# A change to a kernel

A Trainium2 kernel in raw Bass. Each change is traced through the code before it is run; then its result is given, and at the end why.

## The inputs

From the reference program:

~~~python
kernel_name = 'mk_conv_attn_hybrid_d2_conv_nchw512_r4_80571e'
~~~

The reference program's inputs, by name, type and shape:

~~~text
x: float32 [8, 128, 32, 32]
L0_conv_w_proj: float32 [128, 384]
L0_conv_b_proj: float32 [384]
L0_conv_w_out: float32 [128, 128]
L0_conv_b_out: float32 [128]
L1_attn_Wq: float32 [128, 128]
L1_attn_Wk: float32 [128, 128]
L1_attn_Wv: float32 [128, 128]
L1_ffn_Wr: float32 [128, 8]
L1_ffn_br: float32 [8]
L1_ffn_W1: float32 [8, 128, 512]
L1_ffn_b1: float32 [8, 512]
L1_ffn_W2: float32 [8, 512, 128]
L1_ffn_b2: float32 [8, 128]
~~~

## The kernel

This version passes the check below. Parts that the changes do not touch are left out, as marked.

~~~python
import concourse.bass as bass
from concourse import mybir
from contextlib import ExitStack
F32 = mybir.dt.float32
BF16 = mybir.dt.bfloat16
I32 = mybir.dt.int32
U32 = mybir.dt.uint32
ALU = mybir.AluOpType
ACT = mybir.ActivationFunctionType
AX = mybir.AxisListType
B, C, N = 8, 128, 1024
HEADS, DH = 8, 16
G = 2
HG = HEADS // G
GROWS = HG * DH
P = 128
KT = N // P
HALF = N // 2
TILES = B * KT
QK_SCALE = DH ** -0.5
Q_THRESH, K_THRESH, V_THRESH, MASK_THRESH = 0.25, 0.25, 0.3, 0.1
LN_EPS = 1e-5
E, HID = 8, 512
HC = HID // P
PORTIONS = (6, 2)
assert sum(PORTIONS) == B
SLOTS = sum(n * KT + E - 1 for n in PORTIONS)
SECOND = PORTIONS[0] * KT + E - 1
def portion(h):
    tiles = PORTIONS[h] * KT
    return PORTIONS[h], tiles, sum(PORTIONS[:h]) * KT, tiles + E - 1, h * SECOND
PARTS = 3
RUN_A = (0, 0, 3)
RUNS_B = [(0, 1, 2), (0, 2, 1)]
A, BB = 0, 64
RUN_ROWS = DH * 3
MROWS = 2
STEPS = UNITS = B * G
QB = HG * KT // 2
STACK_BUFS, TWIN_BUFS = 3, 2
STACK_DMAS, TWIN_DMAS = 9, 6
LEAD_DMAS = 4
BLOCKS = 2 * KT
S_BANKS, M_BANKS = 4, 3
S_KINDS = ("score", "proj", "v", "bias", "back", "mturn", "out")
M_KINDS = ("max", "oturn")
PROBS = 4
COPY_AT = (KT, 0)
AHEAD_FIRST, AHEAD_MAX = 22, 26
OUTS = 4
ROUNDS = ((0, 4), (1, 5), (2, 0), (3, 1), (4, 2), (5, 3))
def side_jobs(s):
    b, g = s // G, s % G
    jobs = [(10 if g == 0 else 26 - BLOCKS, "oturn", (s, 0))]
    if s:
        jobs.append((2, "oturn", (s - 1, 1)))
    for n in (0, 1):
        q = 2 * s + 1 + n
        if q < 2 * UNITS:
            jobs.append((5 if q == 1 else 4 + 8 * n, "mturn", (q,)))
    if g == 0:
        if b + 1 < B:
            jobs += [(at, "proj", (b + 1, n)) for n, at in enumerate((0, 1, 3, 5))]
        if b:
            jobs += [(6, "back", (b - 1, 1)), (8, "out", (b - 1, 2)), (9, "out", (b - 1, 3))]
        else:
            jobs.append((7, "bias", ()))
    else:
        if b + 1 < B:
            jobs += [(6, "v", (b + 1, 0)), (8, "v", (b + 1, 1))]
        jobs += [(13, "back", (b, 0)), (14, "out", (b, 0)), (15, "out", (b, 1))]
    return jobs
def job_order():
    placed = []
    def put(at, kind, args):
        placed.append((at, len(placed), kind, args))
    m = AHEAD_FIRST
    for t in range(STEPS * BLOCKS):
        maxima = min(2, 2 * UNITS * QB - m)
        put(10 * t, "block", (t // BLOCKS, t % BLOCKS, m, maxima))
        put(10 * t + 12, "pv", (t // BLOCKS, t % BLOCKS))
        m += maxima
        if t % 2 and m < 2 * t + 2 + AHEAD_MAX and maxima:
            for n in range(2):
                put(10 * t + 7, "solo", (m + n,))
            m += 2
    for s in range(STEPS):
        for at, kind, args in side_jobs(s):
            t = s * BLOCKS + at
            put(10 * t + 4, kind, args)
            if kind == "out":
                put(10 * t + 23, "stats", args)
                put(10 * t + 42, "aggr", args)
    t = 10 * STEPS * BLOCKS + 20
    for n, (kind, args) in enumerate([("oturn", (STEPS - 1, 1)), ("back", (B - 1, 1)),
                                      ("out", (B - 1, 2)), ("out", (B - 1, 3)), ("stats", (B - 1, 2)),
                                      ("stats", (B - 1, 3)), ("aggr", (B - 1, 2)), ("aggr", (B - 1, 3))]):
        put(t + n + 30, kind, args)
    placed.sort(key=lambda j: j[:2])
    first = [("proj", (0, n)) for n in range(4)] + [("v", (0, n)) for n in range(2)]
    first += [("solo", (n,)) for n in range(QB + 1)] + [("mturn", (0,))]
    first += [("solo", (n,)) for n in range(QB + 1, AHEAD_FIRST)]
    return first + [j[2:] for j in placed]
def halves(job):
    kind, args = job
    if kind == "solo":
        return [(("max", (args[0], tile)), tile, 1) for tile in range(2)]
    if kind != "block":
        return []
    s, j, m, maxima = args
    met, out = set(), []
    for pair in ROUNDS:
        for tile, n in enumerate(pair):
            use = ("score", (s, 4 * j + n)) if n < HG else ("max", (m + n - HG, tile))
            if n < HG + maxima:
                out.append((use, tile, int(n >= HG or use in met)))
            met.add(use)
    return out
def filled_by(job):
    kind, args = job
    return [job] if kind in S_KINDS + M_KINDS else [use for use, _, last in halves(job) if last]
def begun_by(job):
    kind, args = job
    return [job] if kind in S_KINDS + M_KINDS else [use for use, _, last in halves(job) if use[0] == "max" or not last]
ORDER = job_order()
USES = [use for job in ORDER for use in begun_by(job)]
S_USE = {use: n for n, use in enumerate(u for u in USES if u[0] in S_KINDS)}
M_USE = {use: n for n, use in enumerate(u for u in USES if u[0] in M_KINDS)}
def fill_counts():
    counts, so_far = {}, {}
    for job in ORDER:
        tiles = {use: tile for use, tile, last in halves(job) if last}
        for use in filled_by(job):
            by = (use[0] in S_KINDS, tiles.get(use, 0))
            so_far[by] = so_far.get(by, 0) + 1
            counts[use] = by[1], so_far[by]
    return counts
FILL = fill_counts()
def last_maxima(q):
    last = {}
    for m in range(QB * q, QB * (q + 1)):
        for half in range(2):
            n = M_USE["max", (m, half)]
            last[n % M_BANKS] = max(last.get(n % M_BANKS, (0,)), (n, ("max", (m, half))))
    return [use for _, use in sorted(last.values())]
def stack_dmas(u):
    return STACK_DMAS * (u // STACK_BUFS + 1) - (LEAD_DMAS if u % STACK_BUFS == 0 else 0)
def twin_dmas(u):
    return TWIN_DMAS * (u // TWIN_BUFS + 1) - (LEAD_DMAS if u % TWIN_BUFS == 0 else 0)
def proj_place(n):
    return 1 - n // 2, n % 2
def attention_kernel(nc, sb, psum, sem, x, w_proj, b_proj, w_out, b_out, t_all, mv, ident, identb, parts_dram):
# ... lines 153 to 163 left out
    rest = sb("rest", [P, HALF], F32)
# ... lines 165 to 169 left out
    v_sb = [sb(f"v_sb{i}", [P, KT, HEADS, 32], F32) for i in range(2)]
    probs = sb("probs", [P, PROBS, HG, HALF], F32)
# ... lines 172 to 183 left out
    acc = psum("acc", [P, HALF], F32)
# ... lines 185 to 212 left out
    s_pv = sem("s_pv")
# ... lines 214 to 217 left out
    N_CONST = 4
    PARTS_DMAS = 2 * G
    PUT_DMAS = (2, 3, 2)
    def wait_filled(eng, use):
        by, count = FILL[use]
        eng.wait_ge((s_fill if use[0] in S_KINDS else m_fill)[by], count)
    def wait_taken(eng, use):
        if use[0] in S_KINDS:
            n = S_USE[use]
            eng.wait_ge(s_empty[n % S_BANKS], n // S_BANKS + 1)
        else:
            n = M_USE[use]
            eng.wait_ge(m_empty[n % M_BANKS], n // M_BANKS + 1)
    def block_parts(n):
        s, half = proj_place(n)
        cols = slice(half * HALF, (half + 1) * HALF)
        return full[s][half], [parts[s][:, c if s == 0 else PARTS - 1 - c, cols] for c in range(PARTS)]
    RUNS_AT_A = [(A, *RUN_A)]
    RUNS_AT_B = [(BB, *RUNS_B[0]), (BB + 2 * DH, *RUNS_B[1])]
    RUNS_TWIN = [(0, *RUNS_B[0]), (2 * DH, *RUNS_B[1])]
    def load_q(eng, dst, b, g, runs, halves, done):
        for row, cq, _, n in runs:
            for half in halves:
                eng.dma_start(dst[row:row + n * DH, half, :, :],
                              parts_dram[b % 2, 0, g, cq:cq + n].rearrange("c (d h) n -> (c d) h n", d=DH)
                              [:, :, half * HALF:(half + 1) * HALF]).then_inc(done, 16)
    def load_k(eng, dst, b, g, runs, done, keys=N):
        for row, _, ck, n in runs:
            eng.dma_start(dst[row:row + n * DH, :, :],
                          parts_dram[b % 2, 1, g, ck:ck + n].rearrange("c (d h) n -> (c d) h n", d=DH)
                          [:, :, 0:keys]).then_inc(done, 16)
    with nc.Block() as block:
        @block.sync
        def _(sp):
            def put(b, s, g, c0, n, cols, done):
                sp.dma_start(parts_dram[b % 2, s, g, c0:c0 + n].rearrange("c r n -> r c n")[:, :, cols],
                             parts[s][g * GROWS:(g + 1) * GROWS, c0:c0 + n, cols]).then_inc(done, 16)
            def put_parts(b):
                sp.wait_ge(s_split, b * 4 + 4)
                for s in (1, 0):
                    for g in range(G):
                        put(b, s, g, 0, PARTS, slice(0, N), s_parts)
                sp.wait_ge(s_parts, b * (16 * PARTS_DMAS))
            def load_stack(u):
                i, b, g = u % STACK_BUFS, u // G, u % G
                if u >= STACK_BUFS:
                    wait_filled(sp, ("score", (u - STACK_BUFS, 4 * BLOCKS - 1)))
                else:
                    sp.wait_ge(s_ones, u + 1)
                load_k(sp, stack_k[i], b, g, RUNS_AT_B + RUNS_AT_A, s_stack[i])
                load_q(sp, stack_q[i], b, g, RUNS_AT_B + RUNS_AT_A, (0, 1), s_stack[i])
            def load_twin(u):
                i, b, g = u % TWIN_BUFS, u // G, u % G
                if u >= TWIN_BUFS:
                    wait_filled(sp, ("max", (2 * QB * (u - TWIN_BUFS + 1) - 1, 0)))
                load_k(sp, twin_k[i], b, g, RUNS_TWIN, s_twin[i], HALF)
                load_q(sp, twin_q[i], b, g, RUNS_TWIN, (0, 1), s_twin[i])
            def put_max_rows(q):
                u, half = q // 2, q % 2
                wait_taken(sp, ("mturn", (q,)))
                for r in range(MROWS):
                    sp.dma_start(stack_q[u % STACK_BUFS][RUN_ROWS + r:RUN_ROWS + r + 1, half, :, :]
                                 .rearrange("r h (k n) -> r (h k) n", n=P),
                                 m_rows[half][r * QB:(r + 1) * QB, :]).then_inc(s_mrow[half], 16)
# ... lines 282 to 336 left out
        def _(pool):
# ... lines 338 to 343 left out
            def ones_rows(i):
                pool.memset(stack_k[i][32:64, :, :], 1.0).then_inc(s_ones, 1)
            def max_parts(q):
                i = q % 2
                pool.wait_ge(s_least, q + 1)
                if q >= 2:
                    wait_filled(pool, ("mturn", (q - 2,)))
                pool.tensor_copy(m_parts[i][:, 0, :], neg_max[i][:, :]).then_inc(s_mcast, 1)
                pool.wait_ge(s_mcast, q + 1)
                pool.tensor_tensor(m_parts[i][:, 1, :], neg_max[i][:, :], m_parts[i][:, 0, :],
                                   ALU.subtract).then_inc(s_mp, 1)
            def split(b, n):
                src, part = block_parts(n)
                done = 3 * (4 * (b - 1) + n)
                if n == 0:
                    if b == 1:
                        for i, count in enumerate(PUT_DMAS):
                            pool.wait_ge(s_put[i], 16 * count)
                    else:
                        pool.wait_ge(s_parts, (b - 1) * (16 * PARTS_DMAS))
                wait_taken(pool, ("proj", (b, n)))
                pool.tensor_copy(part[0], src[:, :]).then_inc(s_chain, 1)
                pool.wait_ge(s_chain, done + 1)
                pool.wait_ge(s_split, b * 4 + n)
                pool.tensor_tensor(rest[:, :], src[:, :], part[0], ALU.subtract).then_inc(s_chain, 1)
                pool.wait_ge(s_chain, done + 2)
                pool.tensor_copy(part[1], rest[:, :]).then_inc(s_chain, 1)
                pool.wait_ge(s_chain, done + 3)
                pool.tensor_tensor(part[2], rest[:, :], part[1], ALU.subtract).then_inc(s_split, 1)
            pool.wait_ge(s_const, 2)
            ones_rows(0)
            pool.wait_ge(s_ones, 1)
            pool.wait_ge(s_split, 4)
            for i in range(2):
                pool.memset(v_sb[i][:, :, :, DH:32], 1.0).then_inc(s_const, 1)
            pool.wait_ge(s_const, N_CONST)
            for i in range(1, STACK_BUFS):
# ... lines 381 to 399 left out
        def _(pe):
            def free_bank(use):
                if use[0] in S_KINDS:
                    n = S_USE[use]
                    if n >= S_BANKS:
                        pe.wait_ge(s_empty[n % S_BANKS], n // S_BANKS)
                    return ring[n % S_BANKS]
                n = M_USE[use]
                if n >= M_BANKS:
                    pe.wait_ge(m_empty[n % M_BANKS], n // M_BANKS)
                return slot[n % M_BANKS]
            def unit_ready(q, k):
                u = q // 2
                if q == 0 and k == 0:
                    pe.wait_ge(s_lead, 2 * LEAD_DMAS * 16)
                elif k == 0 and (q % 2 == 0 or q == 1):
                    pe.wait_ge(s_stack[u % STACK_BUFS], 16 * stack_dmas(u))
                    pe.wait_ge(s_twin[u % TWIN_BUFS], 16 * twin_dmas(u))
            def maximum(out, m, half):
                q, k = m // QB, m % QB
                u, qhalf, h, qt = q // 2, q % 2, k // (KT // 2), k % (KT // 2)
                cols = slice(qt * P, (qt + 1) * P)
                if half:
                    rows = slice(BB, BB + RUN_ROWS)
                    return pe.matmul(out[:, :], stack_q[u % STACK_BUFS][rows, qhalf, h, cols],
                                     stack_k[u % STACK_BUFS][rows, h, HALF:N], start=True, stop=True)
                return pe.matmul(out[:, :], twin_q[u % TWIN_BUFS][:, qhalf, h, cols],
                                 twin_k[u % TWIN_BUFS][:, h, :], start=True, stop=True)
            def score(out, s, i, base, start):
                j, h = i // HG, i % HG
                half, kt = j // KT, j % KT
                rows = slice(base, base + RUN_ROWS + (MROWS if base == A else 0))
                return pe.matmul(out[:, :], stack_k[s % STACK_BUFS][rows, h, kt * P:(kt + 1) * P],
                                 stack_q[s % STACK_BUFS][rows, half, h, :], start=start, stop=not start)
            begun = [0, 0]
            first = {}
            def rounds(job):
                if job[0] == "block":
                    s, j = job[1][:2]
                    if j % KT == 0:
                        half = j // KT
                        if half == 0:
                            pe.wait_ge(s_stack[s % STACK_BUFS], 16 * stack_dmas(s))
                        pe.wait_ge(s_mrow[half], (s + 1) * (16 * MROWS))
                for use, tile, last in halves(job):
                    kind, args = use
                    if kind == "max":
                        unit_ready(args[0] // QB, args[0] % QB)
                        maximum(free_bank(use), *args).then_inc(m_fill[tile], 1)
                    elif not last:
                        score(free_bank(use), *args, (A, BB)[tile], True).then_inc(s_begun[tile], 1)
                        begun[tile] += 1
                        first[use] = s_begun[tile], begun[tile]
                    else:
                        pe.wait_ge(*first[use])
                        out = ring[S_USE[use] % S_BANKS]
                        score(out, *args, (A, BB)[tile], False).then_inc(s_fill[tile], 1)
            def pv(s, j):
                half, kt = j // KT, j % KT
                for h in range(HG):
                    wait_taken(pe, ("score", (s, 4 * j + h)))
                if kt == 0:
                    if s or half:
                        pe.wait_ge(s_osb, 2 * s + half)
                    if s % G == 0 and half == 0:
                        for n in range(2):
                            wait_taken(pe, ("v", (s // G, n)))
                for h in range(HG):
                    mm = pe.matmul(acc[32 * h:32 * h + 32, :], v_sb[s // G % 2][:, kt, s % G * HG + h, :],
                                   probs[:, j % PROBS, h, :], start=(kt == 0), stop=(kt == KT - 1))
                mm.then_inc(s_pv, 1)
            pe.wait_ge(s_const, 1)
            for n in range(12):
                pe.transpose(acc[:, n % 4 * P:(n % 4 + 1) * P], ident[:, :], ident[:, :])
            for job in ORDER:
                kind, args = job
                if kind in ("stats", "aggr"):
                    continue
                if kind in ("block", "solo"):
                    rounds(job)
                    continue
                if kind == "pv":
                    pv(*args)
                    continue
                if job == ("mturn", (0,)):
                    pe.wait_ge(s_const, N_CONST)
                if kind == "oturn":
                    s, half = args
                    pe.wait_ge(s_osb, 2 * s + half + 1)
                if kind == "mturn":
                    pe.wait_ge(s_mp, args[0] + 1)
                out = free_bank(job)
                if kind == "mturn":
                    pe.matmul(out[0:MROWS * QB, 0:P], m_parts[args[0] % 2][:, :, :].rearrange("p r k -> p (r k)"),
                              identb[:, :], start=True, stop=True).then_inc(s_fill[0], 1)
                elif kind == "proj":
                    b, n = args
                    s, half = proj_place(n)
                    if n == 0:
                        pe.wait_ge(s_x[b % 2], 16 * (b // 2 + 1))
                    if b == 0:
                        pe.wait_ge(s_perm, 1 if s else 2)
                    pe.matmul(out[:, :], w_qk[s][:, :], xp[b % 2][:, half * HALF:(half + 1) * HALF],
                              start=True, stop=True).then_inc(s_fill[0], 1)
                elif kind == "v":
                    b, half = args
                    w_v = w_all[:, :].rearrange("c (h t d) -> c h t d", t=3, d=DH)[:, :, 2, :]
                    for k in range(KT // 2):
                        tok = half * HALF + k * P
                        mm = pe.matmul(out[:, k * P:(k + 1) * P].rearrange("p (h d) -> p h d", d=DH),
                                       xp[b % 2][:, tok:tok + P], w_v, start=True, stop=True)
                    mm.then_inc(s_fill[0], 1)
                elif kind == "bias":
                    pe.wait_ge(s_wo, 48)
                    pe.matmul(out[:, 0:1], w_o[:, :], b_v[:, :], start=True, stop=True).then_inc(s_fill[0], 1)
                elif kind == "oturn":
                    s, half = args
                    for q in range(KT // 2):
                        mm = pe.transpose(out[:, q * P:(q + 1) * P], o_sb[:, half, q * P:(q + 1) * P], ident[:, :])
                    mm.then_inc(m_fill[0], 1)
                elif kind == "back":
                    b, half = args
                    wait_taken(pe, ("oturn", (2 * b, half)))
                    wait_taken(pe, ("oturn", (2 * b + 1, half)))
                    for q in range(KT // 2):
                        mm = pe.transpose(out[:, q * P:(q + 1) * P], o_t[:, half * (KT // 2) + q, :], ident[:, :])
                    mm.then_inc(s_fill[0], 1)
                elif kind == "out":
                    b, k = args
# ... lines 529 to 531 left out
                    for q in range(2):
                        tok = (2 * k + q) * P
                        dst = out[:, q * C:(q + 1) * C]
                        pe.matmul(dst, o_n[:, k // 2, tok % HALF:tok % HALF + P], w_o[:, :], start=True, stop=False)
                        mm = pe.matmul(dst, xr[:, tok:tok + P], ident[:, :], start=False, stop=True)
                    mm.then_inc(s_fill[0], 1)
        @block.scalar
        def _(act):
            def copy_out(s, half):
                act.wait_ge(s_pv, s * BLOCKS + (half + 1) * KT)
                if s:
                    wait_filled(act, ("oturn", (s - 1, half)))
                act.activation(o_sb[:, half, :], acc[:, :], ACT.Copy).then_inc(s_osb, 1)
            def exp(use):
                s, i = use[1]
                j, h, n = i // HG, i % HG, S_USE[use]
                if h == 0 and s * BLOCKS + j >= PROBS:
                    act.wait_ge(s_pv, s * BLOCKS + j - PROBS + 1)
                if h == 0 and s == 0 and j < PROBS:
                    act.wait_ge(s_split, 4)
                wait_filled(act, use)
                act.activation(probs[:, j % PROBS, h, :], ring[n % S_BANKS][:, :],
                               ACT.Exp).then_inc(s_empty[n % S_BANKS], 1)
            act.wait_ge(s_const, 1)
            act.activation(scratch[:, :], ident[:, 0:1], ACT.Exp)
            act.wait_ge(s_w, 16)
            for s in (1, 0):
                act.activation(w_qk[s][:, :].rearrange("c (g d h) -> c g h d", g=G, d=DH),
                               w_all[:, :].rearrange("c (g h t d) -> c t g h d", g=G, h=HG, t=3)[:, s],
                               ACT.Copy).then_inc(s_perm, 1)
            for job in ORDER:
                kind, args = job
                if kind == "block":
                    for use in filled_by(job):
                        if use[0] == "score":
                            exp(use)
                    s, j = args[:2]
                    if j == COPY_AT[0]:
                        copy_out(s, 0)
                    if j == COPY_AT[1] and s:
                        copy_out(s - 1, 1)
                    continue
                if kind not in S_KINDS:
                    continue
                if job == ("back", (B - 1, 1)):
                    copy_out(STEPS - 1, 1)
                use, n = job, S_USE[job]
                ps, emptied = ring[n % S_BANKS], s_empty[n % S_BANKS]
                if kind == "mturn":
                    q, = args
                    if q >= 2:
                        act.wait_ge(s_mrow[q % 2], q // 2 * (16 * MROWS))
                    wait_filled(act, use)
                    act.activation(m_rows[q % 2][:, :], ps[0:MROWS * QB, 0:P], ACT.Copy).then_inc(emptied, 1)
                elif kind == "proj":
                    b, k = args
                    s, half = proj_place(k)
                    if b:
                        act.wait_ge(s_split, 4 if b == 1 else (b - 1) * 4 + k + 1)
                    wait_filled(act, use)
                    if b == 0 and half == 0:
                        act.wait_ge(*((s_b[1], 16 * G) if s else (s_bq, 1)))
                    bias, scale = (b_q if s == 0 else b_qk[1])[:, 0:1], QK_SCALE if s == 0 else 1.0
                    made = act.activation(full[s][half][:, :], ps[:, :], ACT.Identity, bias=bias, scale=scale)
                    if b == 0:
                        made = act.activation(block_parts(k)[1][0], ps[:, :], ACT.Identity, bias=bias, scale=scale)
                    made.then_inc(emptied, 1)
                elif kind == "v":
                    b, half = args
                    if b >= 2:
                        act.wait_ge(s_pv, (b - 1) * G * BLOCKS)
                    wait_filled(act, use)
                    act.activation(v_sb[b % 2][:, half * (KT // 2):(half + 1) * (KT // 2), :, 0:DH]
# ... lines 605 to 627 left out
        def _(dve):
            def maximum(use):
                m, half = use[1]
                q, k = m // QB, m % QB
                n = M_USE[use]
                if q >= 2 and k == 0:
                    dve.wait_ge(s_mp, q - 1)
                wait_filled(dve, use)
                dve.tensor_reduce(neg_half[q % 2][:, half, k:k + 1], slot[n % M_BANKS][:, :], AX.X, ALU.max,
                                  negate=True).then_inc(m_empty[n % M_BANKS], 1)
            def least(q):
                for use in last_maxima(q):
                    wait_taken(dve, use)
                dve.tensor_tensor(neg_max[q % 2][:, :], neg_half[q % 2][:, 0, :], neg_half[q % 2][:, 1, :],
                                  ALU.min).then_inc(s_least, 1)
            dve.wait_ge(s_b[0], 16 * G)
            dve.tensor_scalar(b_q[:, :], b_qk[0][:, :], QK_SCALE, None, ALU.mult).then_inc(s_bq, 1)
            for n in range(4):
                src, part = block_parts(n)
                wait_taken(dve, ("proj", (0, n)))
                dve.tensor_tensor(probs[:, n, 0, :], src[:, :], part[0], ALU.subtract).then_inc(s_early, 1)
                dve.wait_ge(s_early, 2 * n + 1)
                dve.tensor_copy(part[1], probs[:, n, 0, :]).then_inc(s_early, 1)
            dve.wait_ge(s_early, 8)
            for n in range(4):
                _, part = block_parts(n)
                dve.tensor_tensor(part[2], probs[:, n, 0, :], part[1], ALU.subtract).then_inc(s_split, 1)
            for job in ORDER:
                kind, args = job
                if kind in ("block", "solo"):
                    for use in filled_by(job):
                        if use[0] == "max":
                            maximum(use)
                            q = use[1][0] // QB
                            if use == last_maxima(q)[-1]:
                                least(q)
                elif kind == "oturn":
                    s, half = args
                    b, g = s // G, s % G
                    use, n = job, M_USE[job]
                    heads = slot[n % M_BANKS][:, :].rearrange("p (k h d) -> p k h d", h=HG, d=32)
                    if b and g == 0:
                        wait_filled(dve, ("back", (b - 1, half)))
                    wait_filled(dve, use)
                    dve.reciprocal(inv[half][:, :, :], heads[:, :, :, DH]).then_inc(s_inv, 1)
                    dve.wait_ge(s_inv, 2 * s + half + 1)
                    dve.tensor_tensor(o_t[:, half * (KT // 2):(half + 1) * (KT // 2), g * GROWS:(g + 1) * GROWS]
                                      .rearrange("p k (h d) -> p k h d", d=DH), heads[:, :, :, 0:DH],
                                      inv[half][:, :, :].unsqueeze(3).broadcast_to([P, KT // 2, HG, DH]),
                                      ALU.mult).then_inc(m_empty[n % M_BANKS], 1)
                elif kind == "stats":
# ... lines 679 to 691 left out
def tile_of(ap, n):
    return ap[:, bass.ds(n, 1), :].rearrange("p a s -> p (a s)")
def variances(dve, mv, std, h, s_var):
    _, HT, T0, _, _ = portion(h)
    dve.tensor_scalar(std[:, :], mv[:, T0:T0 + HT, 1], LN_EPS, None, ALU.add).then_inc(s_var, 1)
def roots(act, std, s_var, s_std):
    act.wait_ge(s_var, 1)
    act.activation(std[:, :], std[:, :], ACT.Sqrt).then_inc(s_std, 1)
def inverses(dve, std, rstd, s_std, s_rstd):
    dve.wait_ge(s_std, 1)
    dve.reciprocal(rstd[:, :], std[:, :]).then_inc(s_rstd, 1)
def normalise(eng, out, t_all, mv, rstd, h, n):
    _, _, T0, _, _ = portion(h)
    return eng.tensor_scalar(out, tile_of(t_all, n + T0), mv[:, bass.ds(n + T0, 1), 0],
                             rstd[:, bass.ds(n, 1)], ALU.subtract, ALU.mult)
BANKS = 8
MASKS = [(m, lo, min(lo + HALF, N)) for m in range(KT) for lo in range(m * P, N, HALF)]
TURN_SPIKE = [("turn", (j,)) for j in range(2)] + [("spike", (s, half)) for s in range(2) for half in range(2)]
SPIKE_V = [("spike_v", (j,)) for j in range(2)]
COUNT = [("count", (j,)) for j in range(4)]
MASK = [("mask", m) for m in MASKS]
SPIKE_FIRST = TURN_SPIKE + SPIKE_V
SPIKE_BODY = MASK + TURN_SPIKE + COUNT + SPIKE_V
SPIKE_LAST = MASK + COUNT
assert len(SPIKE_FIRST) == BANKS and len(SPIKE_BODY) % BANKS == 0
def has_diagonal(args):
    m, lo, _ = args
    return lo == m * P
def spike_use(b, n):
    return n % BANKS, b * (len(SPIKE_BODY) // BANKS) + (BANKS + n) // BANKS
def spike_kernel(nc, sb, psum, sem, h, w_t, wq, wk, wv, t_all, mv, stats, mv_batch, mv_b, ident, sync_too, gpsimd_too):
# ... lines 723 to 745 left out
    with nc.Block() as block:
        @block.sync
        def _(sp):
            if h == 0:
                for n, w in enumerate((wq, wk, wv)):
                    sp.dma_start(w_raw[:, n, :], w).then_inc(s_w, 16)
            sync_too(sp)
        @block.gpsimd
        def _(pool):
            pool.memset(causal[:, :], 1.0).then_inc(s_c, 1)
            pool.wait_ge(s_c, 1)
            pool.affine_select(out=causal[:, :], in_=causal[:, :], compare_op=ALU.is_ge, fill=0.0, base=0,
                               pattern=[[1, P]], channel_multiplier=-1).then_inc(s_c, 1)
            gpsimd_too(pool)
            if h == 0:
                pool.wait_ge(s_rstd, 1)
                for b in range(1, HB):
                    pool.wait_ge(s_fill, 2 if b == 1 else (b - 2) * len(SPIKE_BODY) + BANKS + len(MASKS) + 2)
                    for k in range(KT):
                        normalise(pool, z[:, k, :], t_all, mv, rstd, h, b * KT + k).then_inc(s_z, 1)
        @block.tensor
        def _(pe):
            if h == 0:
                pe.wait_ge(s_w, 48)
                for n in range(3):
                    mm = pe.transpose(bank[0][:, n * C:(n + 1) * C], w_raw[:, n, :], ident[:, :])
                mm.then_inc(s_wt, 1)
                pe.wait_ge(s_wc, 1)
            def use(b, n, kind, args, tiles):
# ... lines 775 to 805 left out
                elif kind == "count":
                    for q in range(2):
                        l = args[0] * 2 + q
                        for m in range(l + 1):
                            mm = pe.matmul(out[:, q * C:(q + 1) * C], mask[:, m, l * P:(l + 1) * P],
                                           spikes_v[:, m, :], start=(m == 0), stop=(m == l))
                mm.then_inc(s_fill, 1)
            for n, (kind, args) in enumerate(SPIKE_FIRST):
                use(0, n - BANKS, kind, args, KT)
# ... lines 815 to 820 left out
        def _(act):
# ... lines 822 to 825 left out
            def turned(b, n, j):
                i, _ = spike_use(b, n)
                act.wait_ge(s_fill, b * len(SPIKE_BODY) + (BANKS + n + 1))
                act.activation(zt[:, j * HALF:(j + 1) * HALF], bank[i][:, :], ACT.Copy).then_inc(s_empty[i], 1)
            def masked(b, n, m, lo, hi):
                i, _ = spike_use(b, n)
                act.wait_ge(s_fill, b * len(SPIKE_BODY) + (BANKS + n + 1))
                act.activation(mask[:, m, lo:hi], bank[i][:, 0:hi - lo], ACT.Sign).then_inc(s_empty[i], 1)
            def masks(b):
                for n, args in enumerate(MASKS):
                    if not has_diagonal(args):
                        masked(b, n, *args)
# ... lines 838 to 846 left out
        def _(dve):
# ... lines 848 to 861 left out
            def use(b, n, kind, args):
                i, _ = spike_use(b, n)
                if kind == "turn" or (kind == "mask" and not has_diagonal(args)):
                    return
                dve.wait_ge(s_fill, b * len(SPIKE_BODY) + (BANKS + n + 1))
                ps = bank[i]
                if kind == "spike":
# ... lines 869 to 904 left out
def routing_kernel(nc, sb, psum, sem, h, wr, br, t_all, z_all, mv, ident, pos, pos_out, slot_expert, slot_start, gain,
# ... lines 906 to 912 left out
    before = sb("before", [P, P], BF16)
# ... lines 914 to 922 left out
    count = sb("count", [P, E, HT], F32)
# ... lines 924 to 951 left out
    with nc.Block() as block:
        @block.sync
        def _(sp):
            sp.dma_start(w_r[:, :], wr).then_inc(s_w, 16)
            sp.dma_start(b_r[:, :], br.partition_broadcast(P)).then_inc(s_w, 16)
# ... lines 957 to 972 left out
        def _(pe):
            pe.wait_ge(s_w, 32)
            for n in range(2 * HB + 1):
                if n < 2 * HB:
# ... lines 977 to 979 left out
                    for q in range(4):
                        mm = pe.transpose(ps_t[n % 2][:, q * P:(q + 1) * P], z_all[:, T0 + 4 * n + q, :], ident[:, :])
                    mm.then_inc(s_turn, 1)
                if n:
                    pe.wait_ge(s_zt, n)
                    for q in range(4):
                        t = 4 * (n - 1) + q
                        mm = pe.matmul(ps_logit[:, t * E:(t + 1) * E], zt[:, (n - 1) % 2, q * P:(q + 1) * P], w_r[:, :],
                                       start=True, stop=True)
                    mm.then_inc(s_logit, 1)
            pe.wait_ge(s_chosen, 1)
            pe.wait_ge(s_c, 8)
# ... lines 992 to 995 left out
        def _(act):
            roots(act, std, s_var, s_std)
            for n in range(2 * HB):
                act.wait_ge(s_turn, n + 1)
                if n >= 2:
                    act.wait_ge(s_logit, n - 1)
                act.activation(zt[:, n % 2, :], ps_t[n % 2][:, :], ACT.Copy).then_inc(s_zt, 1)
            act.wait_ge(s_shift, 1)
            act.activation(prob[:, :, :], logit[:, :, :], ACT.Exp).then_inc(s_exp, 1)
# ... lines 1005 to 1007 left out
            def step(instruction):
                steps[0] += 1
                instruction.then_inc(s_v, 1)
                dve.wait_ge(s_v, steps[0])
            def over_e(column):
                return column.unsqueeze(2).broadcast_to([P, HT, E])
# ... lines 1014 to 1063 left out
def expert_kernel(nc, sb, psum, sem, weights, s_ew, s_sent, s_early, ident, slot_expert, slot_start, rows_in, rows_out,
# ... lines 1065 to 1067 left out
    RING = 4
# ... lines 1069 to 1086 left out
    AHEAD = 6
    assert (SLOTS - AHEAD) % RING == 0
    ROUNDS = (SLOTS - AHEAD) // RING
    TURNOVER = (SECOND + 3 - AHEAD) // RING
    assert (SECOND + 3 - AHEAD) % RING == 0
    FETCH = (SECOND - 3 - AHEAD) // RING
    def rounds(i, n):
        return i + n // RING
    with nc.Block() as block:
        @block.sync
        def _(sp):
            def row(s):
                return s * P if isinstance(s, int) else sp.snap(s * P)
            def load(s, r, turned=None):
                first = row(s)
                if turned is not None:
                    sp.wait_ge(s_turn, turned)
                sp.dma_start(x_in[:, r, :], rows_in[bass.ds(first, P), :]).then_inc(s_x[r], 16)
            def store(s, r, h):
                first = row(s - portion(h)[4])
                sp.wait_ge(s_y, s + 1)
                sp.dma_start(rows_out[h][bass.ds(first, P), :], y[:, r, :]).then_inc(s_st[r], 16)
# ... lines 1109 to 1115 left out
            def round_of(i, h):
                for j in range(RING):
                    n = AHEAD + j
                    load(i * RING + (n + 3), (n + 3) % RING, i * RING + n)
                    store(i * RING + (n - 3), (n - 3) % RING, h)
# ... lines 1121 to 1125 left out
            for r in range(RING):
                sp.wait_ge(s_st[r], 16 * len(range(r, SECOND, RING)))
            sp.sem_inc(s_early, 1)
            for i in range(TURNOVER, ROUNDS - 1):
# ... lines 1130 to 1136 left out
            for r in range(RING):
                sp.wait_ge(s_st[r], 16 * len(range(r, SLOTS, RING)))
        @block.gpsimd
        def _(pool):
            gpsimd_too(pool)
        @block.tensor
        def _(pe):
            def turn(s, n, i):
                pe.wait_ge(s_x[n % RING], rounds(i, n) * 16 + 16)
                if n >= 2:
                    pe.wait_ge(s_xt, s - 1)
                pe.transpose(ps_x[n % 2][:, 0:P], x_in[:, n % RING, :], ident[:, :]).then_inc(s_turn, 1)
            def start_of(s):
                return pe.value_load(slot_start[0:1, bass.ds(s, 1)], min_val=0, max_val=(E - 1) * HID)
            def up(s, n):
                pe.wait_ge(s_w1, s + 1)
                pe.wait_ge(s_xt, s + 1)
                if n >= 2:
                    pe.wait_ge(s_gelu, s - 1)
                for k in range(HC):
                    mm = pe.matmul(ps_h[n % 2][:, k * P:(k + 1) * P], w1_of[:, n % 2, k * P:(k + 1) * P],
                                   xt[:, n % 2, :], start=True, stop=True)
                mm.then_inc(s_up, 1)
            def down(s, n, start):
                pe.wait_ge(s_gelu, s + 1)
                if n >= 2:
                    pe.wait_ge(s_y, s - 1)
                for k in range(HC):
                    mm = pe.matmul(ps_y[n % 2][:, 0:C], hid_t[:, n % 2, k * P:(k + 1) * P],
                                   w2_flat[:, bass.ds(start + k * C, C)], start=(k == 0), stop=(k == HC - 1))
                mm.then_inc(s_down, 1)
            pe.wait_ge(s_ew, 64)
            turn(0, 0, 0)
            up(0, 0)
            turn(1, 1, 0)
            regs = [pe.alloc_register(f"start{k}") for k in range(AHEAD + 2)]
            def bodies(s, n, i, count):
                pe.load(regs[0:count], slot_start[0:1, bass.ds(s - 1, count)])
                start = [pe.snap(regs[j], min_val=0, max_val=(E - 1) * HID) for j in range(count)]
                for j in range(count):
                    up(s + j, n + j)
                    turn(s + (j + 1), n + (j + 1), i)
                    down(s + (j - 1), n + (j - 1), start[j])
# ... lines 1180 to 1186 left out
            def gelu(s, n):
                act.wait_ge(s_up, s + 1)
                if n >= 2:
                    act.wait_ge(s_down, s - 1)
                for k in range(HC):
                    last = act.activation(hid_t[:, n % 2, k * P:(k + 1) * P], ps_h[n % 2][:, k * P:(k + 1) * P], ACT.Gelu,
                                          bias=b1_of[:, n % 2, k:k + 1])
                last.then_inc(s_gelu, 1)
# ... lines 1195 to 1199 left out
        def _(dve):
            regs = [dve.alloc_register(f"expert{k}") for k in range(AHEAD + 2)]
            def experts(s, n, count):
                back = min(n, 2)
                dve.load(regs[0:back + count], slot_expert[0:1, bass.ds(s - back, back + count)])
                return {j - back: dve.snap(regs[j], min_val=0, max_val=E - 1) for j in range(back + count)}
            def weights_of(s, n, e):
                if n >= 2:
                    dve.wait_ge(s_up, s - 1)
                    dve.wait_ge(s_gelu, s - 1)
                dve.tensor_copy(b1_of[:, n % 2, :], tile_of(b1_sb, e))
                dve.tensor_copy(w1_of[:, n % 2, :], tile_of(w1_sb, e)).then_inc(s_w1, 1)
            def copy_xt(s, n):
                dve.wait_ge(s_turn, s + 1)
                dve.tensor_copy(xt[:, n % 2, :], ps_x[n % 2][:, 0:P]).then_inc(s_xt, 1)
            def result(s, n, i, e):
                dve.wait_ge(s_down, s + 1)
                if n >= RING:
                    dve.wait_ge(s_st[n % RING], rounds(i, n) * 16)
                dve.tensor_tensor(y[:, n % RING, :], ps_y[n % 2][:, 0:C], tile_of(b2_sb, e), ALU.add).then_inc(s_y, 1)
            dve.wait_ge(s_ew, 64)
            def bodies(s, n, i, count):
                of = experts(s, n, count)
                for j in range(count):
                    weights_of(s + j, n + j, of[j])
                    copy_xt(s + j, n + j)
                    if n + j >= 2:
                        result(s + (j - 2), n + (j - 2), i, of[j - 2])
# ... lines 1228 to 1235 left out
def scatter(pool, h, t, z_all, pos, rows_in, s_sent):
    pool.indirect_dma_start(rows_in, bass.IndirectOffsetOnAxis(ap=pos[:, t:t + 1], axis=0),
                            z_all[:, t, :], None).then_inc(s_sent[h], 16)
def gather(pool, h, z_all, pos_out, rows_out, s_sent, s_back):
    _, HT, T0, _, _ = portion(h)
    pool.wait_ge(s_sent[h], 16 * HT)
    for t in range(T0, T0 + HT):
        pool.indirect_dma_start(z_all[:, t, :], None, rows_out[h],
                                bass.IndirectOffsetOnAxis(ap=pos_out[:, t:t + 1], axis=0)).then_inc(s_back[t // KT], 16)
def result_kernel(nc, sb, psum, sem, z_all, t_all, gain, ident, out, s_back, gpsimd_too):
    RING = 4
# ... lines 1247 to 1252 left out
    with nc.Block() as block:
        @block.gpsimd
        def _(pool):
            gpsimd_too(pool)
        @block.vector
        def _(dve):
            for t in range(TILES):
                dve.wait_ge(s_back[t // KT], 16 * KT)
                dve.scalar_tensor_tensor(out=t_all[:, t, :], in0=z_all[:, t, :], scalar=gain[:, t:t + 1],
                                         in1=t_all[:, t, :], op0=ALU.mult, op1=ALU.add).then_inc(s_add, 1)
        @block.tensor
        def _(pe):
            for n in range(2 * B):
                pe.wait_ge(s_add, 4 * (n + 1))
                if n >= RING:
                    pe.wait_ge(s_oc, n - RING + 1)
                for q in range(4):
                    mm = pe.transpose(ps[n % RING][:, q * P:(q + 1) * P], t_all[:, 4 * n + q, :], ident[:, :])
                mm.then_inc(s_ot, 1)
        @block.scalar
        def _(act):
            for n in range(2 * B):
                act.wait_ge(s_ot, n + 1)
                if n >= RING:
                    act.wait_ge(s_out[n % RING], 16 * (n // RING))
                act.activation(out_t[:, n % RING, :], ps[n % RING][:, :], ACT.Copy).then_inc(s_oc, 1)
        @block.sync
        def _(sp):
            for n in range(2 * B):
                sp.wait_ge(s_oc, n + 1)
                sp.dma_start(out[n // 2, :, n % 2 * HALF:(n % 2 + 1) * HALF],
                             out_t[:, n % RING, :]).then_inc(s_out[n % RING], 16)
            for r in range(RING):
                sp.wait_ge(s_out[r], 16 * len(range(r, 2 * B, RING)))
def build(nc, x, w_proj, b_proj, w_out, b_out, wq, wk, wv, wr, br, w1, b1, w2, b2, out):
    rows_in = nc.dram_tensor("rows_in", [(SLOTS + 1) * P, C], F32).ap()
    rows_out = [nc.dram_tensor(f"rows_out{h}", [portion(h)[3] * P, C], F32).ap() for h in range(2)]
    parts_dram = nc.dram_tensor("parts_dram", [2, 2, G, 3, GROWS, N], BF16).ap()
    def allocators(ctx, tag=""):
        return (lambda n, s, d: ctx.enter_context(nc.sbuf_tensor(n + tag, s, d)),
                lambda n, s, d: ctx.enter_context(nc.psum_tensor(n + tag, s, d)),
                lambda n: ctx.enter_context(nc.semaphore(n + tag)))
# ... lines 1295 to 1324 left out
        def clear_and_load(sp):
            sp.wait_ge(s_clear, 1)
            sp.dma_start(rows_in.rearrange("(s p) c -> p s c", p=P),
                         zeros[:, :].unsqueeze(1).broadcast_to([P, SLOTS + 1, C])).then_inc(s_zero, 16)
            sp.dma_start(w1_sb[:, :, :], w1.rearrange("e c h -> c e h")).then_inc(s_ew, 16)
            sp.dma_start(w2_sb[:, :, :, :], w2.rearrange("e (k p) c -> p e k c", p=P)).then_inc(s_ew, 16)
            sp.dma_start(b1_sb[:, :, :], b1.rearrange("e (k p) -> p e k", p=P),
                         allow_slow_non_contiguous=True).then_inc(s_ew, 16)
            sp.dma_start(b2_sb[:, :, :], b2.partition_broadcast(P)).then_inc(s_ew, 16)
        def clear_zeros(pool):
            pool.memset(zeros[:, :], 0.0).then_inc(s_clear, 1)
        sent_beside = portion(0)[1] * 3 // 5
        def send_first(pool):
            pool.wait_ge(s_zero, 16)
            for t in range(sent_beside):
                scatter(pool, 0, t, z_all, pos, rows_in, s_sent)
        def send_rest(pool):
            for t in range(sent_beside, portion(0)[1]):
                scatter(pool, 0, t, z_all, pos, rows_in, s_sent)
# ... lines 1344 to 1350 left out
        def send_second_fetch_first(pool):
            for t in range(portion(0)[1], TILES):
                scatter(pool, 1, t, z_all, pos, rows_in, s_sent)
            pool.wait_ge(s_early, 1)
            gather(pool, 0, z_all, pos_out, rows_out, s_sent, s_back)
# ... lines 1356 to 1361 left out
_INS = ['x', 'L0_conv_w_proj', 'L0_conv_b_proj', 'L0_conv_w_out', 'L0_conv_b_out', 'L1_attn_Wq', 'L1_attn_Wk',
        'L1_attn_Wv', 'L1_ffn_Wr', 'L1_ffn_br', 'L1_ffn_W1', 'L1_ffn_b1', 'L1_ffn_W2', 'L1_ffn_b2']
def kernel(**inputs):
# ... lines 1365 to 1369 left out
    for name in _INS:
# ... lines 1371 to 1374 left out
        args.append(nc.dram_tensor(f"in_{name}", a.shape, mybir.dt.from_np(a.dtype), kind="ExternalInput").ap())
    args.append(nc.dram_tensor("out_0", (B, C, N), F32, kind="ExternalOutput").ap())
# ... lines 1377 to 1380 left out
~~~

## The check

Each version is built for the chip and then run in the instruction-level simulator with its race detector on. The run must end, and the outputs must be finite and agree with the reference within bounds. A version can fail by a data race, a semaphore race, a deadlock, NaN or inf, wrong values, a read of memory that it has not written, or a refusal by the build. The simulator fills memory that was never written with NaN and refuses most reads of bytes that still belong to an earlier tile.

## Change 1, to the kernel above

~~~diff
--- before.py
+++ after.py
@@ -45,13 +45,13 @@
 S_KINDS = ("score", "proj", "v", "bias", "back", "mturn", "out")
 M_KINDS = ("max", "oturn")
 PROBS = 4
-COPY_AT = (KT, 0)
+COPY_AT = (KT + 1, 1)
 AHEAD_FIRST, AHEAD_MAX = 22, 26
 OUTS = 4
 ROUNDS = ((0, 4), (1, 5), (2, 0), (3, 1), (4, 2), (5, 3))
 def side_jobs(s):
     b, g = s // G, s % G
-    jobs = [(10 if g == 0 else 26 - BLOCKS, "oturn", (s, 0))]
+    jobs = [(10, "oturn", (s, 0))]
     if s:
         jobs.append((2, "oturn", (s - 1, 1)))
     for n in (0, 1):
@@ -78,7 +78,12 @@
     for t in range(STEPS * BLOCKS):
         maxima = min(2, 2 * UNITS * QB - m)
         put(10 * t, "block", (t // BLOCKS, t % BLOCKS, m, maxima))
-        put(10 * t + 12, "pv", (t // BLOCKS, t % BLOCKS))
+        put(10 * t + 2, "rest", (t // BLOCKS, t % BLOCKS, m, maxima))
+        if t % KT in (0, KT - 1):
+            put(10 * t + (21 if t % KT else 23), "pv", (t // BLOCKS, t % BLOCKS, 0, 2))
+        else:
+            for part in range(2):
+                put(10 * t + 21 + 2 * part, "pv", (t // BLOCKS, t % BLOCKS, part, 1))
         m += maxima
         if t % 2 and m < 2 * t + 2 + AHEAD_MAX and maxima:
             for n in range(2):
@@ -105,14 +110,14 @@
     kind, args = job
     if kind == "solo":
         return [(("max", (args[0], tile)), tile, 1) for tile in range(2)]
-    if kind != "block":
+    if kind not in ("block", "rest"):
         return []
     s, j, m, maxima = args
     met, out = set(), []
-    for pair in ROUNDS:
+    for r, pair in enumerate(ROUNDS):
         for tile, n in enumerate(pair):
             use = ("score", (s, 4 * j + n)) if n < HG else ("max", (m + n - HG, tile))
-            if n < HG + maxima:
+            if n < HG + maxima and (kind == "rest") == (r >= len(ROUNDS) // 2):
                 out.append((use, tile, int(n >= HG or use in met)))
             met.add(use)
     return out
@@ -454,8 +459,9 @@
                         pe.wait_ge(*first[use])
                         out = ring[S_USE[use] % S_BANKS]
                         score(out, *args, (A, BB)[tile], False).then_inc(s_fill[tile], 1)
-            def pv(s, j):
+            def pv(s, j, part, count):
                 half, kt = j // KT, j % KT
+                cols = slice(part * (HALF // 2), (part + count) * (HALF // 2))
                 for h in range(HG):
                     wait_taken(pe, ("score", (s, 4 * j + h)))
                 if kt == 0:
@@ -465,9 +471,10 @@
                         for n in range(2):
                             wait_taken(pe, ("v", (s // G, n)))
                 for h in range(HG):
-                    mm = pe.matmul(acc[32 * h:32 * h + 32, :], v_sb[s // G % 2][:, kt, s % G * HG + h, :],
-                                   probs[:, j % PROBS, h, :], start=(kt == 0), stop=(kt == KT - 1))
-                mm.then_inc(s_pv, 1)
+                    mm = pe.matmul(acc[32 * h:32 * h + 32, cols], v_sb[s // G % 2][:, kt, s % G * HG + h, :],
+                                   probs[:, j % PROBS, h, cols], start=(kt == 0), stop=(kt == KT - 1))
+                if part + count == 2:
+                    mm.then_inc(s_pv, 1)
             pe.wait_ge(s_const, 1)
             for n in range(12):
                 pe.transpose(acc[:, n % 4 * P:(n % 4 + 1) * P], ident[:, :], ident[:, :])
@@ -475,7 +482,7 @@
                 kind, args = job
                 if kind in ("stats", "aggr"):
                     continue
-                if kind in ("block", "solo"):
+                if kind in ("block", "rest", "solo"):
                     rounds(job)
                     continue
                 if kind == "pv":
@@ -561,14 +568,14 @@
                                ACT.Copy).then_inc(s_perm, 1)
             for job in ORDER:
                 kind, args = job
-                if kind == "block":
+                if kind in ("block", "rest"):
                     for use in filled_by(job):
                         if use[0] == "score":
                             exp(use)
                     s, j = args[:2]
-                    if j == COPY_AT[0]:
+                    if kind == "block" and j == COPY_AT[0]:
                         copy_out(s, 0)
-                    if j == COPY_AT[1] and s:
+                    if kind == "block" and j == COPY_AT[1] and s:
                         copy_out(s - 1, 1)
                     continue
                 if kind not in S_KINDS:
@@ -654,7 +661,7 @@
                 dve.tensor_tensor(part[2], probs[:, n, 0, :], part[1], ALU.subtract).then_inc(s_split, 1)
             for job in ORDER:
                 kind, args = job
-                if kind in ("block", "solo"):
+                if kind in ("block", "rest", "solo"):
                     for use in filled_by(job):
                         if use[0] == "max":
                             maximum(use)
~~~

### Trace

1. The diff, hunk by hunk.
   - `COPY_AT` goes from (8, 0) to (9, 1). This moves ACT's reads of `acc` and the `s_osb` increments.
   - The `oturn (s, 0)` offset becomes 10 for both values of g.
   - In `job_order`, each block gains a "rest" job at 10t+2. The pv job moves from 10t+12 to 10t+21 or 10t+23, whole when t%8 is 0 or 7 and otherwise in two parts.
   - `halves` gives the first three `ROUNDS` to "block" and the last three to "rest".
   - `pv` takes `part, count`. It slices the columns of `acc` and `probs`, and increments `s_pv` only when `part + count == 2`.
   - The PE, ACT and DVE loops accept "rest". The two `COPY_AT` calls of `copy_out` run only on "block".

2. The `oturn` hunk. BLOCKS = 2*KT = 16, so `26 - BLOCKS` was 10. Nothing changes.

3. The split of `halves`, with maxima = 2.
   - "block" gives (0,A) begun, max(m,1), (1,A) begun, max(m+1,1), (2,A) begun, and (0,B) last.
   - "rest" gives (3,A) begun, (1,B) last, max(m,0), (2,B) last, max(m+1,0), and (3,B) last.
   - Is `met` still right in "rest"? `met.add(use)` runs for every round regardless of the filter, so score 1 counts as met and its flag is 1. The concatenation equals the old list.
   - With maxima = 0, only the max entries drop out.

4. Numbering. `begun_by` and `filled_by` fall through to `halves` for "rest", since that kind is in neither kinds list. Can a ring job slip between block t and its rest?
   - Positions strictly between 10t and 10t+2 hold only 10(t-2)+21 = 10t+1, a pv job. Side jobs sit at +4 and solos at +7.
   - "aggr" at 10(t-4)+42 = 10t+2 ties with "rest", but it uses no ring number and is placed later.
   - So `S_USE`, `M_USE` and `FILL` keep the begin and fill order between scores, maxima and side jobs. `first[use]`, set in "block", is read in "rest" on the same engine, and `pe.wait_ge(*first[use])` still stands between the two row tiles writing one bank.

5. Order of pv against itself.
   - t=0 is whole, at 23.
   - t=1 has parts at 31 and 33.
   - t=2 has parts at 41 and 43.
   - t=6 has parts at 81 and 83.
   - t=7 is whole, at 91.
   - t=8 is whole, at 103.
   - The last, t=255, is at 2571, before the tail jobs at 2610.
   - The order is monotone.

6. Accumulation in `acc`. At kt=0, `cols` is 0:512 and start=True for each head, on partitions 32h to 32h+31. Does a column half lose its bits? The Trainium skill's PSUM page states that a first matmul clears the whole bank on the quadrants it writes, and that others add where the bit is set. Only kt=0 starts, all 512 columns are then set, and heads lie in different quadrants. Parts 0:256 and 256:512 for kt 1 to 6 add once each, and kt=7 adds to all. The sums are complete. Operands have matching free size 256 with full 128-row contraction, and the output is one contiguous bank slice.

7. `s_pv`. Each (s, j) increments once, from part 1 or from the whole job, giving 256 in total. Part 0 has no increment of its own. The Trainium skill's TensorE page says matmuls start and complete in program order, so the increment on part 1's last matmul covers part 0's reads of `probs`.

8. Reuse of `probs`. The exp of t at h=0 waits `s_pv >= t-3`, which means pv(t-4) is finished. Score 0 is filled in "block", and exps 1 to 3 follow in "rest" on ACT after that wait.
   - t=4: pv(0) is at 23, before block 4 at 40.
   - t=12: pv(8) is at 103, before 120.
   - t=11: pv(7) is at 91, before 110.
   - No cycle arises, and the write is ordered. In the other direction, both parts of pv run `wait_taken` for the four scores of their block.
   - The early DVE use of `probs` is still closed by `act.wait_ge(s_split, 4)` at h=0 of j<4.

9. Does ACT deadlock in `copy_out(s, 0)`? It runs after exp 0 of block 16s+9 and waits `s_pv >= 16s+8`.
   - For s=0, pv(7) is at 91, directly after block 9 at 90 on PE.
   - PE needs banks for scores 0 to 2 of block 9. Their predecessors four uses back are block 8's scores or an earlier side job, all taken by ACT before the copy.
   - pv(7) needs only the exps of block 7. PE therefore reaches it without this copy.
   - "rest" 9 at 92 may need nothing beyond banks freed earlier.
   - Block 9's maxima use DVE slots, and DVE does not wait on this copy for them.

10. Is `acc` protected from the next start? pv(8) at 103 waits `s_osb >= 1`, which ACT supplies after block 9's exp at 90. For s=1, copy_out(0,1) runs at block 17 and waits `s_pv >= 16`. pv(15) is at 171, after block 17 at 170. pv(16) is at 183 and waits `s_osb >= 2`. Had kt=0 been placed at +21 it would still follow, so +23 only adds slack. At the end, copy_out(15,1) comes at "back" (7,1) with `s_pv` = 256 reached at 2571. PE's `oturn (15,1)` at 2610 waits `s_osb >= 32`, which ACT can give without any later PE work.

11. `o_sb` and the turns. `oturn (s,0)` at 10(16s+10)+4 follows the copy at block 16s+9. `oturn (s-1,1)` at 10(16s+2)+4 follows the copy at block 16s+1. The overwrite of `o_sb` waits for the previous step's oturn, e.g. copy_out(1,0) waits for `oturn (0,0)` at 104, long before block 25. `back` (b-1,1) at offset 6 still follows offset 2.

12. `v_sb`. ACT's v(b) waits `s_pv >= 32(b-1)`. For b=2 it is issued at block 54 or 56, and needs pv(31) at 331. This closes.

13. Stack and twin loads. `wait_filled(sp, ("score", (u-3, 63)))` names a use now filled in "rest", and `FILL` contains it with the same count. The `s_mrow` wait stays in "block", ahead of "rest" on the same queue. DVE's order of maxima is unchanged, so the `use == last_maxima(q)[-1]` test still fires once.

14. Left-out lines. Parts of the sync, pool and DVE programs (282 to 336, 381 to 399, 679 to 691) may use `ORDER`. They are not shown and are not guessed at.

15. Weighing. The riskiest new access is ACT's delayed read of `acc` against the next group's start. It is closed by `pe.wait_ge(s_osb, 2 * s + half)` and by `act.wait_ge(s_pv, ...)`, whose pv falls just after block j=9 or j=1. The split accumulation is closed by whole-width starts and in-order matmuls. No fault was found, so a pass is expected.

Verdict before the run: it passes the check (chance of passing: 90 in 100).

### Result

The version passed the check. It also gave the right result on a Trainium2 chip.

## Why change 1 passed

A near version deadlocked:

~~~text
DeadlockException: Deadlock detected!
simulate(): machine quiescent with 32 timeline(s) still parked — deadlock:
  core 0 I-11754: parked on SemWait { wait: SyncWait { sync_type: semaphore, id: 144, ant_name: Some("s_pv"), wait_mode: sem_ge_imm, wait_value: Some(8), wait_reg: None }, receive_overhead_ns: 8 }
  core 0 I-126: parked on SemWait { wait: SyncWait { sync_type: semaphore, id: 116, ant_name: Some("s_empty1"), wait_mode: sem_ge_imm, wait_value: Some(17), wait_reg: None }, receive_overhead_ns: 0 }
[cut]
~~~

From that version to this one:

~~~diff
--- before.py
+++ after.py
@@ -460,7 +460,7 @@
                         out = ring[S_USE[use] % S_BANKS]
                         score(out, *args, (A, BB)[tile], False).then_inc(s_fill[tile], 1)
-            def pv(s, j, part, n):
+            def pv(s, j, part, count):
                 half, kt = j // KT, j % KT
-                cols = slice(part * (HALF // 2), (part + n) * (HALF // 2))
+                cols = slice(part * (HALF // 2), (part + count) * (HALF // 2))
                 for h in range(HG):
                     wait_taken(pe, ("score", (s, 4 * j + h)))
@@ -474,5 +474,5 @@
                     mm = pe.matmul(acc[32 * h:32 * h + 32, cols], v_sb[s // G % 2][:, kt, s % G * HG + h, :],
                                    probs[:, j % PROBS, h, cols], start=(kt == 0), stop=(kt == KT - 1))
-                if part + n == 2:
+                if part + count == 2:
                     mm.then_inc(s_pv, 1)
             pe.wait_ge(s_const, 1)
~~~

The easiest place to break was the new parameter of `pv`. The body still contains `for n in range(2): wait_taken(pe, ("v", (s // G, n)))`, which runs when kt is 0, half is 0 and `s % G == 0`. The near version named the parameter `n`, so for pv(0,0), called with part 0 and count 2, the loop left n = 1. `if part + n == 2` was then false and `s_pv` missed an increment. `cols` had already been computed, so the matmuls were still right.

After pv(0,7), `s_pv` stood at 7. ACT's `copy_out(0, 0)` waits for (half + 1) * KT = 8, which is the `s_pv` wait value in the message. The eighth increment would have had to come from pv(0,8), whose first matmul stands behind a wait for `s_osb` 1, which only that copy supplies. By the order in `ORDER`, PE stops even before that job: in block 10 it needs the bank of score 1 of block 9, whose exp stands behind the copy on ACT. The wait on `s_empty1` at 17 matches `wait_taken(sp, ("mturn", (2,)))` in `put_max_rows`, since that job is use 65 of the ring; it is likely the sync engine waiting for a bank that the blocked ACT never empties, though the message does not name the engine.

Here the parameter is `count`, so `if part + count == 2` reads the caller's value and every (s, j) increments once. The copies then get the count they wait for: on PE, pv(0,7) at 91 stands directly after block 9 at 90, and PE reaches it without needing the copy. The deciding rule is Python's name rebinding, seen in the code.

The trace in hindsight. The forecast was right. Step 7 decided it: "Each (s, j) increments once" is true, but the step did not test `count` against the local loop `for n in range(2)`, which is where the near version failed. Steps 9 and 10 correctly gave the waits on `s_pv` and `s_osb`, which become circular once an increment is missing. Step 9's "may need nothing beyond banks freed earlier" was a guess. Step 14 left unseen ORDER loops open; the pass settles that they did not fail in the simulator, and the chip run gave the right result.

To carry over. When a function gains a parameter that a later condition reads, check that no loop variable in its body rebinds that name, above all where the condition guards a semaphore increment; test it on the calls that enter the loop.
